# A change to a kernel

A Trainium2 kernel in raw Bass. Each change is traced through the code before it is run; then its result is given, and at the end why.

## The inputs

From the reference program:

~~~python
kernel_name = 'mk_decoder_preln_d1_seqx_r8_20c5a9'
~~~

The reference program's inputs, by name, type and shape:

~~~text
x: float32 [8, 128, 128]
ctx_1024: float32 [8, 128, 128]
L0_attn_Wq: float32 [128, 128]
L0_attn_Wk: float32 [128, 128]
L0_attn_Wv: float32 [128, 128]
L0_attn_Wo: float32 [128, 128]
L0_attn_log_c: float32 []
L0_attn_log_beta: float32 []
L0_xattn_igate_kernel: float32 [384, 4]
L0_xattn_igate_bias: float32 [4]
L0_xattn_fgate_kernel: float32 [384, 4]
L0_xattn_fgate_bias: float32 [4]
L0_xattn_outnorm_scale: float32 [128]
L0_ffn_router_w: float32 [8, 128]
L0_ffn_gate_w: float32 [8, 128, 256]
L0_ffn_gate_b: float32 [8, 256]
L0_ffn_up_w: float32 [8, 128, 256]
L0_ffn_up_b: float32 [8, 256]
L0_ffn_down_w: float32 [8, 256, 128]
L0_ffn_down_b: float32 [8, 128]
~~~

## The kernel

This version passes the check below. Parts that the changes do not touch are left out, as marked.

~~~python
import numpy as np
import concourse.bass as bass
from concourse import mybir
from contextlib import ExitStack
B, S, D = 8, 128, 128
NT = B * S
H, DH = 16, 8
XH, XD = 4, 32
E, F, FC = 8, 256, 2
CB = 4
NCH = B // CB
CT = CB * S
# ... lines 13 to 19 stand in the diff
          (22, 1): [("back", 0, 9)], (23, 1): [("late", 0), ("late", 1)], (24, 0): [("late", 2)],
          (24, 1): [("late", 3), ("late", 4), ("late", 5)], (25, 0): [("late", 6)],
          (25, 1): [("late", 7), ("late", 8)], (26, 1): [("late", 9), ("late", 10)], (27, 0): [("late", 11)],
          (27, 1): [("late", 12), ("late", 13), ("back", 1, 5)], (28, 1): [("back", 1, 6)],
          (29, 1): [("back", 1, 7)], (30, 1): [("back", 1, 8)], (36, 2): [("back", 1, 9)]}
PE_AT = {(13, 5): [("front", 0, 1), ("of_context", 0)], (14, 6): [("of_rows", 0)],
         (22, 1): [("back", 0, 8), ("outs", 6), ("back", 0, 9), ("outs", 7)], (28, 1): [("back", 1, 5)],
# ... lines 27 to 32 stand in the diff
NU = 2 * B
M0 = NU + 6
WS = 3
LOWS = 2 * NCH
# ... lines 37 to 42 stand in the diff
C_BLK = 128
C_CM = 256
C_NSEL = 320
C_COL = C_NSEL
(K_ONE, K_C, K_G1, K_G2, K_M3, K_M36, K_EPS, K_SEPS, K_R8, K_HALF, K_1, K_HEPS, K_EPSB) = range(13)
# ... lines 48 to 67 left out
def constants():
    c = np.zeros((128, C_TOT), np.float32)
    p = np.arange(128)
    d = p // 4 % DH
# ... lines 72 to 114 left out
def decoder_layer(nc, x, ctx, ctx_t, wq_t, wk_t, wv_t, wo_t, log_c, log_beta, gates_k, gates_b,
# ... lines 116 to 121 left out
    with es:
        def sb(name, shape, dt=fp32):
            return es.enter_context(nc.sbuf_tensor(name, shape, dt))
        def over(old, shape, dt=fp32, at=0):
            n = int(np.prod(shape[1:]))
            axes = " ".join("abcd"[:len(shape) - 1])
            flat = old[0:shape[0], at:at + n]
            flat = flat if dt == fp32 else flat.bitcast(dt)
            return flat.rearrange(f"p ({axes}) -> p {axes}", **dict(zip("abcd", shape[1:])))
        def sem(name):
            return es.enter_context(nc.semaphore(name))
        q_dram = nc.dram_tensor("q_split", [NP, 4, SLOTS, DH, 4, PT_], bf16, kind="Internal").ap()
        k_dram = nc.dram_tensor("k_split", [NP, SLOTS, 2, 2, DH, 4, PT_], bf16, kind="Internal").ap()
        n_dram = nc.dram_tensor("n_split", [NP, 2, 2, DH, 4, PT_], bf16, kind="Internal").ap()
# ... lines 136 to 139 left out
        headblk = cf[:, C_BLK:C_BLK + 128]
        col = lambda k, p=slice(0, 128): cf[p, C_COL + k:C_COL + k + 1]
# ... lines 142 to 153 left out
        vmean = sb("vmean", [128, NCH, CB, XH])
# ... lines 155 to 161 left out
        wgu = over(wgu_mem, [128, E, 2, F])
        gub = sb("gub", [128, 2, E * FC])
        db = sb("db", [E, D])
        bst = sb("bst", [128, 2, CB, 6])
        mv = sb("mv", [128, 2, CB, 2])
        rs = sb("rs", [128, 2, 5, CB])
# ... lines 168 to 174 stand in the diff
        w1 = over(wgu_mem, [128, 2, CT])
        wd = over(proj_mem, [128, E * FC, D])
        u0, u1 = (wgu_mem[:, n * CT:(n + 1) * CT].bitcast(bf16).rearrange("p (s t) -> p s t", s=2) for n in (2, 3))
        split_mem = sb("split_mem", [128, NCH * SLOTS * CT])
        split = [split_mem[:, n * SLOTS * CT:(n + 1) * SLOTS * CT].bitcast(bf16)
                 .rearrange("p (s n t) -> p s n t", s=2, n=SLOTS) for n in range(NCH)]
        ctxT = over(split_mem, [128, NT], at=2048)
        ksl = sb("ksl", [128, CT], bf16)
        nsl = sb("nsl", [128, NCH, CT], bf16)
        vab = sb("vab", [128, B, 2, 4, 72])
        sk_, sn_ = ([sb(f"{n}{k}", [128, 4 * PB, 2, S], bf16) for k in range(2)] for n in ("stk", "stn"))
        sq_ = [sb(f"stq{k}", [128, 4, PT_], bf16) for k in range(2)]
        dist_mem = sb("dist_mem", [128, 10 * UW])
        e2 = over(dist_mem, [128, 2, UW])
        l1 = over(dist_mem, [128, 2, UW], at=2 * UW)
        sqn = sb("sqn", [128, UW])
        wt = over(dist_mem, [128, 2, UW], at=4 * UW)
        da = over(dist_mem, [128, 2, UW], at=6 * UW)
        prod = over(dist_mem, [128, 2, UW], at=8 * UW)
# ... lines 194 to 202 left out
        pT = over(proj_mem, [128, 2, UW], at=4 * CT)
        o_sb = sb("o_sb", [128, H, DH + 1])
        o_rec = sb("o_rec", [128, H])
        o_n = sb("o_n", [128, PB, H, DH])
# ... lines 207 to 209 left out
        gpre = sb("gpre", [128, NCH, CB, 2 * XH])
        gf = sb("gf", [128, NCH, 4, CB * XH])
        runmax = sb("runmax", [80, NCH, S])
        tops = runmax[:, :, :].rearrange("p c s -> p (c s)").bitcast(bf16).rearrange("p (c s two) -> p c s two", c=NCH, two=2)[:, :, :, 1]
        rblk = sb("rblk", [80, XH, S], bf16)
        aT = sb("aT", [128, NCH, CB * XH])
        enm = sb("enm", [128, NCH, CB * XH])
        dT = over(split_mem, [128, 2, XH, S], at=4096)
        cT = over(split_mem, [128, 2, XH, S], at=5120)
        hs = over(split_mem, [128, CB, XH, XD + 1], at=3072)
        hden = sb("hden", [128, 5, CB * XH])
        hn = over(split_mem, [128, CB * XH, XD], at=6144)
        hq = over(split_mem, [128, CB * XH, XD], at=7168)
        hst = over(split_mem, [128, 8, CB * XH], at=3072 + CB * XH * (XD + 1))
# ... lines 224 to 229 left out
        wtsT = sb("wtsT", [E, CT])
        x3T = over(dist_mem, [128, NT])
# ... lines 232 to 235 left out
        sil = over(dist_mem, [128, 2, CT], at=3 * NT)
        hT = over(dist_mem, [128, 4, CT], at=4 * NT)
        yw = over(dist_mem, [128, CB, D], at=NT)
        P1 = es.enter_context(nc.psum_tensor("P1", [128, 2, 512], fp32))
        P2 = es.enter_context(nc.psum_tensor("P2", [128, 2, 512], fp32))
        P3 = es.enter_context(nc.psum_tensor("P3", [128, 2, 512], fp32))
# ... lines 242 to 248 stand in the diff
                 "x1_done gt_done causal_done nmT_full t_full pv_done oT_full wo_full g_full pre_done l1p_done "
                 "lf_done cs_full aT_done ar_full rm_done rx_done rt_full em_done enm_done ex_full dT_done cT_done hs_done hr_done lg_full "
                 "lg_done re_done rexp_done wts_done wT_full wT_done bias_full acc_done xhl_done w_ready "
                 "whi_done gu_full sil_done h_done y_full y_done added qk_full par_ln o_rec_done nm0_done nm1_done "
                 "qk2_full hh_full hvar_done xhi_done wg_done xblk_zero passed blk_done "
                 "zeroed zeroed_n v_spread").split()
        sm = {n: sem(n) for n in names}
# ... lines 256 to 261 stand in the diff
            def __init__(self, i, k):
                self.i, self.k = i, k
            def __add__(self, d):
                return At(self.i, self.k + d)
            def __sub__(self, d):
                return At(self.i, self.k - d)
            def there(self):
                return self.i is not None or 0 <= self.k < NU
            def n(self, more=0):
                v = self.k + more
                if self.i is None:
# ... lines 273 to 275 left out
            def batch(self, more=0):
                v = 2 * (self.k // 4) + (self.k % 2) + more
                if self.i is None:
# ... lines 279 to 283 left out
        def wait(eng, name, n):
            if n is None or (isinstance(n, int) and n <= 0):
                return
            eng.wait_ge(sm[name], n)
        def pass_waits(eng):
            eng.sem_inc(sm["passed"], 1)
        def steps(step, first, last):
            for s in range(first, last + 1):
# ... lines 292 to 299 left out
        NO = {(k, c): 2 * k + c for k in range(3) for c in range(NCH)}
        HG = (((0, 4),), ((0, 4),))
        MV = ("mv0_done", "mv1_done", "mv2_done")
        def chunk(t, c):
            return t[:, c * CB:(c + 1) * CB]
        def tok(t, c, b=None):
# ... lines 306 to 330 stand in the diff
                sp.dma_start(sn_[k][last, :, j, :], norms).then_inc(stack_in[k], 16)
        def joint_bank(t):
            return PO[:, 384:512] if t.k == NU - 1 else PM[:, 0:128]
        def top_bank(t):
            return P2[0:24, 1, 0:64] if t.k in (NU - 3, NU - 2, NU - 1) and t.i is None else PM[0:24, 0:64]
        def front_banks(c):
            return (P1[:, 0, :], P1[:, 1, :]) if c == 0 else (P3[:, 0, :], P3[:, 1, :])
        def rows_bank(c):
            return PM[:, :] if c == 0 else P3[:, 0, :]
        def exp_bank(m):
            return P1[:, m % 2, :] if m < CB else P3[:, 0, :]
        def qk_bank(m):
            return P2[:, 0, :] if m < CB else PM[:, :]
        def cross_bank(m):
            return (P2[:, 1, :], PM[:, :])[m % 2] if m < CB else P3[:, 1, :]
        def back_banks(c):
            return (P1[:, 0, :], P1[:, 1, :]) if c == 0 else (P3[:, 0, :], P3[:, 1, :])
        def router_banks(c):
            return (PO[:, :], PO[:, :]) if c == 0 else (P3[:, 0, :], P3[:, 1, :])
        def y_bank(z, b):
            if z < 2 * E - 1:
                return PO[:, b * D:(b + 1) * D]
            return (PM[:, 0:D], P3[:, 0, 0:D], P3[:, 1, 0:D], PO[:, 0:D])[b]
        @block.sync
        def _(sp):
# ... lines 356 to 358 left out
            sp.dma_start(wq_sb[:, :], wq_t).then_inc(sm["wqkv_in"], 16)
            sp.dma_start(wk_sb[:, :], wk_t).then_inc(sm["wqkv_in"], 16)
            sp.dma_start(wv_sb[:, :], wv_t).then_inc(sm["wqkv_in"], 16)
# ... lines 362 to 375 left out
            for k in range(2):
                for j in range(2):
                    ones = slice(j * HALF + 6 * DH + 3, j * HALF + 6 * DH + 6)
                    sp.dma_start(sn_[k][ones, :, j, :], stack_init).then_inc(sm["stack0"], 16)
            sp.wait_ge(sm["stack0"], 64)
            def store_q(n, done):
                sp.wait_ge(sm["qsplit_done"], n // 2 + 1)
                sp.wait_ge(sm["low_done"], n // 2 * 2 + 2)
                cols = slice(n % 2 * PT_, (n % 2 + 1) * PT_)
                for jk in range(4):
                    rows = slice(jk * 32, (jk + 1) * 32)
                    sp.dma_start(q_dram[n, jk].rearrange("s d g t -> (d g) s t"),
                                 split[n // 2][rows, 0, :, cols]).then_inc(done, 16)
            def store_kn(n, k_done, n_done=None):
                sp.wait_ge(sm["split_done"], n // 2 + 1)
                cols = slice(n % 2 * PT_, (n % 2 + 1) * PT_)
                sp.dma_start(k_dram[n].rearrange("s j k d g t -> (j k d g) s t"),
                             split[n // 2][:, 1, :, cols]).then_inc(k_done, 16)
                if n_done is None:
                    return
                sp.dma_start(n_dram[n].rearrange("j k d g t -> (j k d g) t"), nsl[:, n // 2, cols]).then_inc(n_done, 16)
            def next_stack(bp, k):
# ... lines 398 to 408 stand in the diff
            next_stack(1, 0)
            store_q(2, stored[2])
            store_kn(2, stored[2], stored[2])
            next_stack(1, 1)
            store_q(3, stored[3])
            store_kn(3, stored[3], stored[3])
# ... lines 415 to 421 left out
            for bp in range(3, NP):
                for k in range(2):
                    next_stack(bp, k)
# ... lines 425 to 437 left out
        def _(pool):
            link = linker(pool, "chain_p")
            pool.memset(eps_col[:, :], LN_EPS).then_inc(sm["init_done"], 1)
            for k in range(2):
                pool.memset(sn_[k][:, :, :, :].rearrange("p g j t -> p (g j t)").bitcast(fp32), 0.0).then_inc(sm["zeroed_n"], 1)
            link(pool.memset(vab[:, :, :, :, :], 0.0))
            for k in range(2):
                v4 = [vab[:, :, k, n, :].rearrange("p b (h n) -> p b h n", n=DH + 1) for n in range(4)]
# ... lines 446 to 452 left out
            pool.memset(ctx1[:, :, :, XD], 1.0).then_inc(sm["init_done"], 1)
# ... lines 454 to 457 left out
            for c in range(NCH):
                for s in range(2):
                    pool.wait_ge(sm["split_c"], 2 * c + s + 1)
                    first_mid, low = ((3, 5), (2, 0))[s]
                    pool.tensor_tensor(split[c][:, s, low, :], r1[:, s, :], split[c][:, s, first_mid, :],
                                       ALU.subtract).then_inc(sm["low_done"], 1)
            pool.wait_ge(sm["cf_in"], 16)
            def step(s):
                g = s - 1
                if g.there():
                    wait(pool, "dist_done", g.n(1))
                    row = dist[:, g.k % 4, :]
                    cm = cf[:, C_CM:C_CM + ST]
                    cm2 = cm.unsqueeze(1).broadcast_to([128, 2, ST])
                    ends = row[:, 256:512].rearrange("p (j n) -> p j n", j=2)[:, :, 64:128].rearrange("p j (q n) -> p j q n", q=2)
                    pool.tensor_tensor(ends, ends, cm.unsqueeze(1).unsqueeze(1).broadcast_to([128, 2, 2, ST]), ALU.add)
                    for strip in (3, 1):
                        end = strip_of(row, strip)[:, :, strip * ST:(strip + 1) * ST]
# ... lines 476 to 484 left out
            def blocks(c):
                pool.wait_ge(sm["xblk_zero"], 16 * (c + 1))
                pool.wait_ge(sm["xT_done"], NO[1, c] + 1)
                for h in range(XH):
                    r = slice(h * XD, (h + 1) * XD)
                    link(pool.tensor_copy(xblk[c][r, :, h, :], tok(xT, c)[r, :].rearrange("p (b s) -> p b s", b=CB)))
                pool.sem_inc(sm["blk_done"], 1)
            def centre(c):
                pool.wait_ge(sm["ctx_in"], 32)
                pool.wait_ge(sm["vmean_done"], c + 1)
# ... lines 495 to 501 stand in the diff
                    pool.tensor_copy(v4[1][0:96, :, :, 0:DH], v4[0][0:96, :, :, 0:DH])
                    last = pool.tensor_copy(v4[3][0:HALF, :, 0:8:2, 0:DH], v4[0][0:HALF, :, 0:8:2, 0:DH])
                last.then_inc(sm["v_spread"], 1)
            for s in range(-1, NU + 1):
# ... lines 506 to 511 left out
            def prepare(z):
# ... lines 513 to 520 left out
                pool.tensor_tensor(lo, w, hi, ALU.subtract).then_inc(sm["w_ready"], 1)
# ... lines 522 to 536 left out
        def _(act):
            link = linker(act, "chain_a")
            A = act.activation
            act.preload_act_table_set("natural_log_exp_and_others")
            def parameters():
                act.wait_ge(sm["cf_in"], 16)
                act.wait_ge(sm["par_in"], 32)
                link(A(par_w[:, 0, :], par[:, :], ACT.Abs))
                link(A(par_w[:, 1, :], par_w[:, 0, :], ACT.Exp, scale=-1.0))
                A(par_w[:, 2, :], par_w[:, 1, :], ACT.Ln, bias=col(K_1)).then_inc(sm["par_ln"], 1)
            def rstd_start(n, var, eps, done, before, store):
                act.wait_ge(sm[before], n)
                link(A(store[0], var, ACT.Ln, bias=eps))
                A(store[1], store[0], ACT.Exp, scale=-0.5).then_inc(sm[done], 1)
            def norm_rstd(k, c):
                n = NO[k, c]
                wait(act, "xn_done", CB * (n - 1))
                rstd_start(CB * (c + 1), mv[:, n % 2, :, 1], eps_col[:, :], "r0_done", MV[k],
                           (rs[:, n % 2, 0, :], rs[:, n % 2, 1, :]))
# ... lines 556 to 576 stand in the diff
                wait(act, "split_done", c)
                for s in range(2):
                    act.wait_ge(sm["nrm_full"], 2 * c + s + 1)
# ... lines 580 to 598 stand in the diff
                wait(act, "t_full", t.n(1))
                wait(act, "pv_done", t.n(-1))
                if t.k == 0:
                    act.wait_ge(sm["low_done"], LOWS)
                    act.wait_ge(sm["split_done"], LOWS // 2)
                A(pT[:, t.k % 2, :], P3f, ACT.Exp, scale=nbeta[:, :]).then_inc(sm["pT_done"], 1)
            def outputs(x):
                act.wait_ge(sm["oT_full"], x.batch(1))
                wait(act, "wo_full", x.batch())
                A(oT[:, :], joint_bank(x), ACT.Copy).then_inc(sm["oT_done"], 1)
            def log_product(s):
                wait(act, "prod_done", s.n(1))
                wait(act, "ds_done", s.n())
                A(lp[:, :], prod[:, s.k % 2, :], ACT.Ln, scale=16.0).then_inc(sm["lp_done"], 1)
            def tops_taken(t):
                wait(act, "nmT_full", t.n(1))
                wait(act, "t_full", t.n())
                A(shift[0:24, :], top_bank(t).bitcast(bf16), ACT.Copy).then_inc(sm["shift_done"], 1)
            def distance(s):
                wait(act, "lp_done", s.n(1))
                wait(act, "t_full", s.n(-3))
                A(dist[:, s.k % 4, :], lp[:, :], ACT.Exp, scale=0.5).then_inc(sm["ds_done"], 1)
            def step(s):
# ... lines 622 to 624 left out
                if u.there():
# ... lines 626 to 628 left out
                    A(e2[:, p, :], P1f, ACT.Relu).then_inc(sm["e2_done"], 1)
                if u.there():
                    wait(act, "e2_done", u.n(1))
                    wait(act, "da_done", u.n(-1))
                    A(l1[:, p, :], e2[:, p, :], ACT.Ln, scale=LN_SHIFT, bias=LN_SHIFT * ATT_EPS).then_inc(sm["l1_done"], 1)
# ... lines 634 to 640 left out
                if u.there():
                    wait(act, "n1_full", u.n(1))
                    wait(act, "wt_done", u.n())
                    A(sqn[:, :], P2f, ACT.Square, scale=8 ** -0.5, bias=8 ** -0.5).then_inc(sm["sqn_done"], 1)
# ... lines 645 to 648 left out
                if u.there():
                    wait(act, "sqn_done", u.n(1))
                    wait(act, "prod_done", u.n(-1))
                    A(wt[:, p, :], sqn[:, :], ACT.Square, bias=0.5).then_inc(sm["wt_done"], 1)
# ... lines 653 to 660 left out
            def front(c, k):
# ... lines 662 to 665 left out
                if k == 2:
                    act.wait_ge(sm["tr_full"], n + 1)
                    A(tok(xT, c), rows_bank(c), ACT.Copy).then_inc(sm["xT_done"], 1)
                if k == 3:
# ... lines 670 to 672 left out
                    A(f[0], f[0], ACT.Ln, bias=1.0).then_inc(sm["l1p_done"], 1)
                if k == 4:
                    act.wait_ge(sm["em_done"], c + 1)
                    A(enm[:, c, :], gf[:, c, 3, :], ACT.Exp, scale=-1.0).then_inc(sm["enm_done"], 1)
            def rows(m):
# ... lines 678 to 684 left out
            def outs(m):
                act.wait_ge(sm["hh_full"], m + 1)
                if m == CB:
                    act.wait_ge(sm["hvar_done"], 1)
                    act.wait_ge(sm["hn_done"], 1)
                heads = cross_bank(m)[:, 0:132].rearrange("p (h n) -> p h n", h=XH)
                A(hs[:, m % CB, :, :], heads, ACT.Copy)
                A(hq[:, m % CB * XH:(m % CB + 1) * XH, :], heads[:, :, 0:XD], ACT.Square).then_inc(sm["hs_done"], 1)
            def back(c, k):
# ... lines 694 to 699 left out
                if k == 6:
                    evacuate_xT(n, back_banks(c)[0], tok(x3T, c))
                    act.wait_ge(sm["xT_done"], n + 1)
                    A(tok(xhi, c), tok(x3T, c), ACT.Copy).then_inc(sm["xhi_done"], 1)
                if k == 7:
                    act.wait_ge(sm["re_done"], c + 1)
                    e = rt[:, 2, :, :] if c == 0 else PM[:, 228:388].rearrange("p (k b e) -> p k b e", b=CB, e=E)[:, 2, :, :]
                    A(e, rt[:, 1, :, :], ACT.Exp).then_inc(sm["rexp_done"], 1)
                if k == 8:
                    act.wait_ge(sm["wT_full"], c + 1)
                    wait(act, "bias_full", c)
                    A(wtsT[:, :], router_banks(c)[0][0:E, :], ACT.Copy).then_inc(sm["wT_done"], 1)
            def silu(z):
                for f in range(FC):
# ... lines 714 to 716 left out
                    A(sil[:, f, :], (P1, P2)[f][:, 0, :], ACT.Silu, bias=gub[:, 0, one:one + 1]).then_inc(sm["sil_done"], 1)
# ... lines 718 to 772 left out
        def _(dve):
# ... lines 774 to 776 left out
            V.memset(sk_[1][:, :, :, :], 0.0).then_inc(sm["zeroed"], 1)
# ... lines 778 to 791 left out
            def root_seed(var, eps, t, half, r):
# ... lines 793 to 796 left out
                link(V.tensor_scalar(r.bitcast(i32), t.bitcast(i32), -1, 0x5F3759DF, ALU.mult, ALU.add))
            def root_step(t, half, r, to=None):
                link(V.tensor_tensor(t, half, r, ALU.mult))
                link(V.tensor_tensor(t, t, r, ALU.mult))
                link(V.scalar_tensor_tensor(r if to is None else to, t, 1.5, r, ALU.add, ALU.mult))
# ... lines 802 to 808 left out
            def norm_rows(n, src, c):
                p = n % 2
                if n != NO[2, 1]:
                    dve.wait_ge(sm["r0_done"], n + 1)
                    refine(mv[:, p, :, 1], LN_EPS, rs[:, p, 1, :], rs[:, p, 2, :], rs[:, p, 4, :])
                wait(dve, "tr_full", n)
                for b in range(CB):
                    V.tensor_scalar(xn[:, b, :], src[:, c * CB + b, :], mv[:, p, b, 0:1], rs[:, p, 4, b:b + 1],
                                    ALU.subtract, ALU.mult).then_inc(sm["xn_done"], 1)
            for c in range(NCH):
# ... lines 819 to 824 left out
            V.tensor_copy(wg[:, 2 * XH:], cf[:, C_MEAN:C_MEAN + XH])
            V.tensor_tensor(wg[:, 0:2 * XH], wg_raw[:, 1, :], wg_raw[:, 2, :], ALU.add).then_inc(sm["wg_done"], 1)
            for c in range(NCH):
                for s in range(2):
# ... lines 829 to 837 stand in the diff
                    dve.wait_ge(sm["wn_done"], 2 * c + s + 1)
                    link(V.scalar_tensor_tensor(w1[:, s, :], u0[:, s, :], col(K_G1), wn[:, s, :], ALU.mult, ALU.add))
                    link(V.tensor_copy(u1[:, s, :], w1[:, s, :]))
                    dst = split[c][:, 0, 6, :] if s == 0 else ksl[:, :]
                    last = V.scalar_tensor_tensor(dst, u1[:, s, :], col(K_G2), w1[:, s, :], ALU.mult, ALU.add)
                    if s == 0:
                        last.then_inc(sm["qsplit_done"], 1)
                    else:
                        link(last)
                V.tensor_scalar(split[c][:, 1, 7, :], ksl[:, :], col(K_M3), None, ALU.mult)
                V.tensor_scalar(nsl[:, c, :], ksl[:, :], col(K_M36), None, ALU.mult).then_inc(sm["split_done"], 1)
            def at(s, place):
                stages = dict(front=front, back=back, stat=stat, late=late)
                for stage, *which in DVE_AT.get((s, place), ()):
                    stages[stage](*which)
            def taken(t):
# ... lines 854 to 857 left out
                o = PO[:, bl * 144:(bl + 1) * 144].rearrange("p (h n) -> p h n", n=DH + 1)
                V.tensor_copy(o_sb[:, :, :], o).then_inc(sm["o_copied"], 1)
            def inverted(t):
                dve.wait_ge(sm["o_copied"], t.batch(1))
                V.reciprocal(o_rec[:, :], o_sb[:, :, DH]).then_inc(sm["o_rec_done"], 1)
            def divided(t):
                dve.wait_ge(sm["o_rec_done"], t.batch(1))
                V.tensor_tensor(o_n[:, t.k % 2, :, :], o_sb[:, :, 0:DH],
                                o_rec[:, :].unsqueeze(2).broadcast_to([128, H, DH]), ALU.mult).then_inc(sm["o_done"], 1)
# ... lines 867 to 871 left out
            def far_argument(s):
# ... lines 873 to 876 left out
                V.scalar_tensor_tensor(da[:, p, :], l1[:, p, :], 2.0, P2f, ALU.mult, ALU.add).then_inc(sm["da_done"], 1)
# ... lines 878 to 883 left out
            def product(s):
# ... lines 885 to 887 left out
                V.scalar_tensor_tensor(prod[:, p, :], e2[:, p, :], ATT_EPS, wt[:, p, :], ALU.add,
                                       ALU.mult).then_inc(sm["prod_done"], 1)
# ... lines 890 to 895 left out
            def lowest(low, part):
# ... lines 897 to 904 left out
                if part == 1:
                    wait(dve, "nm0_done", low.n(1))
                    V.tensor_tensor(nm[:, low.k % 2, 1, :], nm[:, low.k % 2, 0, :], nm_top[:, low.k % 2, 0:8],
                                    ALU.subtract).then_inc(sm["nm1_done"], 1)
                if part == 2:
                    wait(dve, "nm1_done", low.n(1))
                    V.tensor_tensor(nm[:, low.k % 2, 2, :], nm[:, low.k % 2, 1, :], nm_top[:, low.k % 2, 8:16],
                                    ALU.subtract).then_inc(sm["nm_done"], 1)
# ... lines 913 to 951 left out
            def stat(b):
# ... lines 953 to 955 left out
                V.bn_aggr(mv[:, p, b % CB, :], bst[:, p, b % CB, :]).then_inc(sm["mv1_done"], 1)
            def front(c, k):
# ... lines 958 to 975 left out
                if k == 4:
                    dve.wait_ge(sm["l1p_done"], c + 1)
                    V.tensor_tensor(gf[:, c, 2, :], gf[:, c, 1, :], gf[:, c, 0, :], ALU.subtract).then_inc(sm["lf_done"], 1)
                if k == 5:
                    dve.wait_ge(sm["cs_full"], c + 1)
                    V.tensor_copy(gf[:, c, 1, :], G[:, 48:64])
                    V.tensor_tensor(aT[:, c, :].rearrange("p (b h) -> p b h", b=CB), gpre[:, c, :, 0:XH],
                                    G[:, 48:64].rearrange("p (b h) -> p b h", b=CB), ALU.subtract).then_inc(sm["aT_done"], 1)
                if k == 6:
# ... lines 985 to 987 left out
                    V.tensor_tensor_scan(runmax[0:CB * XH, c, :], R, one, -3e38, ALU.max, ALU.mult).then_inc(sm["rm_done"], 1)
# ... lines 989 to 994 left out
                    V.tensor_tensor(rblk[:, :, :], tops[:, c, :].unsqueeze(1).broadcast_to(full),
                                    cb[0:80, B_HEAD:B_HEAD + XH].unsqueeze(2).broadcast_to(full), ALU.mult).then_inc(sm["rx_done"], 1)
# ... lines 997 to 999 left out
            def rows(m):
# ... lines 1001 to 1003 left out
                V.scalar_tensor_tensor(cT[:, m % 2].rearrange("p h s -> p (h s)"), qk_bank(m), XD ** -0.5,
                                       dT[:, m % 2].rearrange("p h s -> p (h s)"), ALU.mult,
                                       ALU.mult).then_inc(sm["cT_done"], 1)
# ... lines 1007 to 1017 left out
            def denominator(c, g):
                den, st, gain = scratch(c)
                b0, b1, some, _ = group(c, g)
# ... lines 1021 to 1027 left out
            def variance(c, g):
                den, st, gain = scratch(c)
                b0, b1, some, _ = group(c, g)
                link(V.tensor_reduce(st[:, 5, some], hq[:, some, :], AX.X, ALU.add))
                link(V.scalar_tensor_tensor(st[:, 5, some], st[:, 5, some], 1.0 / XD, hden[:, 2, some], ALU.mult, ALU.mult))
                V.tensor_tensor(st[:, 2, some], st[:, 5, some], hden[:, 2, some], ALU.mult).then_inc(sm["hvar_done"], 1)
            def gained(c, g):
                den, st, gain = scratch(c)
                b0, b1, some, _ = group(c, g)
                dve.wait_ge(sm["hs_done"], CB * c + b1)
                V.tensor_tensor(gain[:, some, :].rearrange("p (b h) n -> p b h n", h=XH), hs[:, b0:b1, :, 0:XD],
                                scale_row[:, :].rearrange("p (h n) -> p h n", h=XH).unsqueeze(1).broadcast_to([128, b1 - b0, XH, XD]),
                                ALU.mult).then_inc(sm["hn_done"], 1)
            def head_root(c, g):
                b0, b1, some, _ = group(c, g)
# ... lines 1043 to 1048 left out
            def normed(c, g):
                den, st, gain = scratch(c)
                b0, b1, some, count = group(c, g)
                dve.wait_ge(sm["hn_done"], count)
                link(V.tensor_tensor(gain[:, some, :], gain[:, some, :],
                                     hst[:, 7, some].unsqueeze(2).broadcast_to([128, (b1 - b0) * XH, XD]), ALU.mult))
            def joined(c, g):
                den, st, gain = scratch(c)
                b0, b1, some, _ = group(c, g)
                t = slice(c * CB + b0, c * CB + b1)
                link(V.tensor_tensor(x2[:, t, :], x1[:, t, :], gain[:, some, :].rearrange("p (b h) n -> p b (h n)", h=XH), ALU.add))
            def second_stats(c, g):
                b0, b1, _, _ = group(c, g)
# ... lines 1062 to 1083 left out
            def late(k):
# ... lines 1085 to 1103 left out
                if k == 10:
                    dve.wait_ge(sm["mv2_done"], 2 * CB)
# ... lines 1106 to 1108 left out
            def back(c, k):
# ... lines 1110 to 1113 left out
                if k == 6:
                    dve.wait_ge(sm["xhi_done"], c + 1)
                    V.tensor_tensor(tok(xlo, c), tok(x3T, c), tok(xhi, c), ALU.subtract).then_inc(sm["xhl_done"], 1)
# ... lines 1117 to 1128 left out
                if k == 8:
# ... lines 1130 to 1141 left out
                    V.tensor_tensor(chunk(wts, c), route[4][:, :, :], rsum[:, 3, :].unsqueeze(2).broadcast_to(all_), ALU.mult).then_inc(sm["wts_done"], 1)
# ... lines 1143 to 1148 left out
            def hidden(z):
                for f in range(FC):
# ... lines 1151 to 1153 left out
                    V.scalar_tensor_tensor(hT[:, z % 2 * 2 + f, :], (P1, P2)[f][:, 1, :], gub[:, 1, one:one + 1],
                                           sil[:, f, :], ALU.add, ALU.mult).then_inc(sm["h_done"], 1)
# ... lines 1156 to 1175 left out
            def tail():
# ... lines 1177 to 1222 left out
                front(1, 6)
                head(0, 0, 0)
                front(1, 7)
                head(0, 0, 1)
                head(0, 0, 2)
                rows(4)
# ... lines 1229 to 1232 left out
                rows(5)
                back(0, 5)
                rows(6)
                back(0, 6)
                rows(7)
                back(0, 7)
                back(0, 8)
# ... lines 1240 to 1249 left out
        def _(pe):
            def mm(out_, lhsT, rhs, start=True, stop=True, **more):
                return nc.tensor.matmul(out_, lhsT, rhs, start=start, stop=stop, **more)
            def transpose_rows(n, P):
                for b in range(CB):
# ... lines 1255 to 1281 stand in the diff
            def scores(u, P, right, done):
                k, bl = u.k % 4 // 2, u.k % 2
                for strip in (3, 2, 1, 0):
                    for g in range(4):
                        q = sq_[k][:, g, bl * S + strip * ST:bl * S + (strip + 1) * ST]
# ... lines 1287 to 1295 stand in the diff
                    stages[stage](*which)
            def projected(t):
                pe.wait_ge(sm["oT_done"], t.batch(1))
                mm(joint_bank(t), oT[:, :], wo_sb[:, :]).then_inc(sm["wo_full"], 1)
            def values(t):
# ... lines 1301 to 1306 left out
                out_ = PO[:, bl * 144:(bl + 1) * 144]
                for g in range(4):
                    for n in (0, 2, 4, 1, 3):
                        w = pT[:, t.k % 2, n * S + g * ST:n * S + (g + 1) * ST]
                        first = 2 * (4 * k + g)
                        if n == 4:
                            last = mm(out_[ST:2 * ST, first * 9:first * 9 + 18], w, vab[:, b, k, 3, g * 18:(g + 1) * 18])
                            continue
                        for strip, j, _ in BLOCKS[n]:
                            of = {3: 0, 2: 1, 0: 2}[strip]
                            at_ = (first + j) * 9
                            last = mm(out_[strip * ST:(strip + 1) * ST, at_:at_ + 9], w,
                                      vab[:, b, k, of, (2 * g + j) * 9:(2 * g + j + 1) * 9])
                last.then_inc(sm["pv_done"], 1)
            def maxima(t):
                wait(pe, "nm_done", t.n(1))
                wait(pe, "shift_done", t.n())
                if t.k == NU - 4:
                    pe.wait_ge(sm["xT_done"], NO[1, 0] + 1)
# ... lines 1326 to 1328 left out
                    x_ = t - 3
                    if x_.ends_batch():
                        wait(pe, "x1_done", x_.batch(1))
                mm(top_bank(t).bitcast(bf16), nm_top[:, t.k % 2, :], ident_b,
                   is_transpose=True).then_inc(sm["nmT_full"], 1)
# ... lines 1334 to 1339 stand in the diff
                    strip, j, _ = block[0]
                    c1, c2 = B_SEL + 2 * strip + j, B_SEL2 + (n - 2) * S
                    pick = cb[:, c1:c1 + 1].to_broadcast([128, S]) if len(block) == 1 else cb[:, c2:c2 + S]
                    last = mm(to, pick, shift[:, :], start=False)
                last.then_inc(sm["t_full"], 1)
            def joined(t):
# ... lines 1346 to 1351 left out
                mm(joint_bank(t), o_n[:, t.k % 2, :, :].rearrange("p h n -> p (h n)"), ident, is_transpose=True).then_inc(sm["oT_full"], 1)
            def step(s):
                k_ = s.k
                u = s + 1
                if u.there():
# ... lines 1357 to 1370 stand in the diff
                if t.ends_batch():
                    projected(t)
                t = s - 3
                if t.there():
# ... lines 1375 to 1384 left out
            pe.wait_ge(sm["init_done"], 2)
# ... lines 1386 to 1388 left out
            def of_context(c):
# ... lines 1390 to 1392 left out
                for b in range(CB):
                    last = mm(G[:, b * 3 * XH:(b + 1) * 3 * XH], tok(ctxT, c, b), wg[:, :])
                last.then_inc(sm["gc_full"], 1)
            def of_rows(c):
                G = front_banks(c)[1]
                pe.wait_ge(sm["xT_done"], NO[1, c] + 1)
                if c == 1:
                    pe.wait_ge(sm["vmean_done"], c + 1)
                for b in range(CB):
                    last = mm(G[:, 96 + b * 2 * XH:96 + (b + 1) * 2 * XH], tok(xT, c, b), wg_raw[:, 0, :])
# ... lines 1403 to 1406 left out
            def front(c, k):
# ... lines 1408 to 1410 left out
                if k == 3:
                    pe.wait_ge(sm["lf_done"], c + 1)
                    mm(G[:, 48:64], tri[:, :], gf[:, c, 2, :]).then_inc(sm["cs_full"], 1)
                if k == 4:
                    pe.wait_ge(sm["aT_done"], c + 1)
                    mm(Z[0:CB * XH, 0:S], aT[:, c, :], ident, is_transpose=True).then_inc(sm["ar_full"], 1)
                if k == 5:
                    pe.wait_ge(sm["rm_done"], c + 1)
                    mm(G[:, 64:80], runmax[0:CB * XH, c, :], ident[0:CB * XH, 0:CB * XH], is_transpose=True).then_inc(sm["rt_full"], 1)
# ... lines 1420 to 1434 left out
            def qk(m):
# ... lines 1436 to 1443 left out
                mm(qk_bank(m), tok(ctxT, c, b), xblk[c][:, b].rearrange("p h s -> p (h s)")).then_inc(sm["qk2_full"], 1)
            def outs(m):
# ... lines 1446 to 1454 left out
            def back(c, k):
# ... lines 1456 to 1460 left out
                if k == 6:
                    pe.wait_ge(sm["xT_done"], NO[2, c] + 1)
# ... lines 1463 to 1478 left out
            def gate_up(z):
                c = z // E
                pe.wait_ge(sm["w_ready"], z + 1)
                if z == 0:
                    pe.wait_ge(sm["exp_in"], 48)
                    pe.wait_ge(sm["lg_done"], 1)
                    pe.wait_ge(sm["xT_done"], NO[2, 0] + 1)
# ... lines 1486 to 1608 left out
~~~

## The check

Each version is built for the chip and then run in the instruction-level simulator with its race detector on. The run must end, and the outputs must be finite and agree with the reference within bounds. A version can fail by a data race, a semaphore race, a deadlock, NaN or inf, wrong values, a read of memory that it has not written, or a refusal by the build. The simulator fills memory that was never written with NaN and refuses most reads of bytes that still belong to an earlier tile.

## Change 1, to the kernel above

~~~diff
--- before.py
+++ after.py
@@ -13,7 +13,7 @@
 PB = 2
 NP = B // PB
 PT_ = PB * S
-ACT_AT = {(13, 1): [("front", 0, 0)], (14, 2): [("front", 0, 2)], (22, 1): [("back", 0, 8), ("outs", 6)], (22, 2): [("outs", 7)],
+ACT_AT = {(0, 1): [("copy_values", 1, 0)], (1, 1): [("copy_values", 1, 1)], (13, 1): [("front", 0, 0)], (14, 2): [("front", 0, 2)], (22, 1): [("back", 0, 8), ("outs", 6)], (22, 2): [("outs", 7)],
           (28, 1): [("back", 1, 6)], (29, 2): [("back", 1, 7)], (32, 1): [("back", 1, 8)]}
 DVE_AT = {(9, 5): [("stat", 0)], (10, 4): [("stat", 1)], (12, 4): [("stat", 2)], (13, 3): [("stat", 3)],
           (13, 7): [("front", 0, 1)],
@@ -27,6 +27,7 @@
          (29, 1): [("back", 1, 6)], (32, 1): [("back", 1, 8)], (36, 2): [("back", 1, 9)]}
 POOL_BLOCKS = 1
 WAIT_BIAS = 13
+WARM_UP = (8, 1)
 WARM = (3, 5)
 LAST_STEP = 14
 HALF = S // 2
@@ -37,6 +38,7 @@
 UW = 640
 ST = S // 4
 SLOTS = 8
+EARLY_Q, EARLY_K = 6, 7
 LN_EPS, ATT_EPS, HEAD_EPS = 1e-5, 1e-8, 1e-6
 FAR = 1e30
 C_ID = 0
@@ -168,7 +170,6 @@
         xn = sb("xn", [128, CB, D])
         xT = sb("xT", [128, NT])
         proj_mem = sb("proj_mem", [128, 8 * CT])
-        qkf = over(proj_mem, [128, 2, CT])
         qk_sq = over(proj_mem, [128, 2, CT], at=2 * CT)
         wn = over(proj_mem, [128, 2, CT], at=4 * CT)
         r1 = over(proj_mem, [128, 2, CT], at=6 * CT)
@@ -242,7 +243,7 @@
         PO = es.enter_context(nc.psum_tensor("PO", [128, 512], fp32))
         PM = es.enter_context(nc.psum_tensor("PM", [128, 512], fp32))
         names = ("cf_in par_in cb_in wqkv_in misc_in ctx_in exp_in stack0 out_done qsplit_done "
-                 "q0_stored k0_stored hn_done mv0_done mv1_done mv2_done r0_done xn_done tr_full xT_done v_full nrm_full qkf_done "
+                 "q0_stored k0_stored hn_done mv0_done mv1_done mv2_done r0_done xn_done tr_full xT_done v_full nrm_full first_done "
                  "sq_done v_done wn_done split_b split_c split_done low_done centred vmean_done gc_full coef_done init_done chain_a "
                  "chain_d chain_p d2_full n1_full e2_done l1_done sqn_done wt_done lp_done ds_done pT_done "
                  "shift_done oT_done ge_done da_done sel_done prod_done dist_done nm_done o_copied o_done "
@@ -256,6 +257,7 @@
         x_in = [sem(f"x_in{c}") for c in range(NCH)]
         stored = [sem(f"stored{p}") for p in range(NP)]
         stack_in = [sem(f"stack_in{k}") for k in range(2)]
+        parts_in = [sem(f"parts_in{k}") for k in range(2)]
         P1f, P2f, P3f = (P[:, :, :].rearrange("p a n -> p (a n)")[:, 0:UW] for P in (P1, P2, P3))
         block = es.enter_context(nc.Block())
         class At:
@@ -306,25 +308,15 @@
             return t[:, c * CT:(c + 1) * CT] if b is None else t[:, c * CT + b * S:c * CT + (b + 1) * S]
         def wide(t, *shape):
             return t.broadcast_to(list(shape))
-        def load_stack(sp, bp, k, first=False):
+        def load_stack(sp, bp, k):
             n = bass.ds(bp, 1)
             half = [slice(j * HALF, (j + 1) * HALF) for j in range(2)]
-            if first:
-                for j in range(2):
-                    rows = slice((2 * j + k) * 32, (2 * j + k + 1) * 32)
-                    last = slice(j * HALF + HALF - DH, (j + 1) * HALF)
-                    sp.dma_start(sn_[k][last, :, j, :], nsl[rows, 0, 0:PT_].rearrange("p (b t) -> p b t", t=S)).then_inc(stack_in[k], 16)
-                sp.wait_ge(sm["q0_stored"], 64)
             for j in range(2):
                 q = q_dram[n, 2 * j + k].rearrange("a s d g t -> (a s d) (g t)")
                 sp.dma_start(sq_[k][half[j], :, :].rearrange("p g t -> p (g t)"), q).then_inc(stack_in[k], 16)
-            if first:
-                sp.wait_ge(sm["k0_stored"], 16)
             for j in range(2):
                 keys = k_dram[n, :, j, k].rearrange("a s d g (b t) -> (a s) d (g b) t", t=S)
                 sp.dma_start(sk_[k][half[j], :, j, :], keys).then_inc(stack_in[k], 16)
-            if first:
-                return
             for j in range(2):
                 last = slice(j * HALF + HALF - DH, (j + 1) * HALF)
                 norms = n_dram[n, j, k].rearrange("a d g (b t) -> (a d) (g b) t", t=S)
@@ -398,11 +390,49 @@
                 sp.wait_ge(sm["d2_full"], bp * 4 + (2 * k - 2))
                 sp.wait_ge(sm["n1_full"], bp * 4 + (2 * k - 2))
                 load_stack(sp, bp, k)
-            store_q(0, sm["q0_stored"])
-            store_kn(0, sm["k0_stored"])
+            def q_slot(k, slot):
+                for j in range(2):
+                    rows, to = slice((2 * j + k) * 32, (2 * j + k + 1) * 32), j * HALF + slot * DH
+                    sp.dma_start(sq_[k][to:to + DH, :, :], split[0][rows, 0, slot, 0:PT_]).then_inc(parts_in[k], 16)
+            def last_keys(k):
+                for j in range(2):
+                    rows = slice((2 * j + k) * 32, (2 * j + k + 1) * 32)
+                    last = slice(j * HALF + HALF - DH, (j + 1) * HALF)
+                    for t, row in ((sk_, split[0][rows, 1, SLOTS - 1, 0:PT_]), (sn_, nsl[rows, 0, 0:PT_])):
+                        sp.dma_start(t[k][last, :, j, :], row.rearrange("p (b t) -> p b t", t=S)).then_inc(parts_in[k], 16)
+            def early_queries(k):
+                for j in range(2):
+                    q = q_dram[0, 2 * j + k, 0:EARLY_Q].rearrange("s d g t -> (s d) (g t)")
+                    to = slice(j * HALF, j * HALF + EARLY_Q * DH)
+                    sp.dma_start(sq_[k][to, :, :].rearrange("p g t -> p (g t)"), q).then_inc(stack_in[k], 16)
+            def early_keys(k):
+                for j in range(2):
+                    keys = k_dram[0, 0:EARLY_K, j, k].rearrange("s d g (b t) -> s d (g b) t", t=S)
+                    to = slice(j * HALF, j * HALF + EARLY_K * DH)
+                    sp.dma_start(sk_[k][to, :, j, :], keys).then_inc(stack_in[k], 16)
+            sp.wait_ge(sm["low_done"], 1)
+            for jk in range(4):
+                rows = slice(jk * 32, (jk + 1) * 32)
+                sp.dma_start(q_dram[0, jk, 0:EARLY_Q].rearrange("s d g t -> (d g) s t"),
+                             split[0][rows, 0, 0:EARLY_Q, 0:PT_]).then_inc(sm["q0_stored"], 16)
+            for k in range(2):
+                q_slot(k, SLOTS - 1)
+            sp.wait_ge(sm["low_done"], 2)
+            sp.dma_start(k_dram[0, 0:EARLY_K].rearrange("s j k d g t -> (j k d g) s t"),
+                         split[0][:, 1, 0:EARLY_K, 0:PT_]).then_inc(sm["k0_stored"], 16)
+            sp.wait_ge(sm["q0_stored"], 64)
+            for k in range(2):
+                early_queries(k)
+            sp.wait_ge(sm["qsplit_done"], 1)
+            for k in range(2):
+                q_slot(k, EARLY_Q)
             sp.wait_ge(sm["zeroed"], 1)
-            for k in range(2):
-                load_stack(sp, 0, k, first=True)
+            sp.wait_ge(sm["k0_stored"], 16)
+            early_keys(0)
+            sp.wait_ge(sm["split_done"], 1)
+            last_keys(0)
+            early_keys(1)
+            last_keys(1)
             store_q(1, stored[1])
             store_kn(1, stored[1], stored[1])
             sp.wait_ge(stored[1], 96)
@@ -495,7 +525,7 @@
                 pool.tensor_tensor(chunk(ctx1, c)[:, :, :, 0:XD], chunk(ctx_sb, c).rearrange("p b (h d) -> p b h d", h=XH),
                                    vmean[:, c, :, :].unsqueeze(3).broadcast_to([128, CB, XH, XD]), ALU.add).then_inc(sm["centred"], 1)
             def spread(c):
-                pool.wait_ge(sm["v_done"], c + 1)
+                pool.wait_ge(sm["v_done"], 2 * c + 2)
                 rows = slice(c * CB, (c + 1) * CB)
                 for k in range(2):
                     v4 = [vab[:, rows, k, n, :].rearrange("p b (h n) -> p b h n", n=DH + 1) for n in range(4)]
@@ -556,21 +586,29 @@
             def evacuate_xT(n, src, dst):
                 act.wait_ge(sm["tr_full"], n + 1)
                 A(dst, src, ACT.Copy).then_inc(sm["xT_done"], 1)
+            def copy_values(c, k):
+                act.wait_ge(sm["v_full"], c + 1)
+                v4 = [vab[:, c * CB:(c + 1) * CB, k, n, :].rearrange("p b (h n) -> p b h n", n=DH + 1) for n in range(4)]
+                A(v4[0][:, :, :, 0:DH], P3[:, 0, :].rearrange("p (b k h n) -> p b k h n", b=CB, k=2, h=8)[:, :, k, :, :],
+                  ACT.Copy)
+                A(v4[2][96:128, :, :, 0:DH],
+                  PO[96:128, :].rearrange("p (b k h n) -> p b k h n", b=CB, k=2, h=8)[:, :, k, :, :], ACT.Copy)
+                A(v4[3][HALF:128, :, 1:8:2, 0:DH],
+                  P3[HALF:128, 1, 0:256].rearrange("p (b k h n) -> p b k h n", b=CB, k=2, h=4)[:, :, k, :, :],
+                  ACT.Copy).then_inc(sm["v_done"], 1)
             act.wait_ge(sm["init_done"], 1)
             norm_rstd(0, 0)
             parameters()
             evacuate_xT(NO[0, 0], PM[:, :], tok(xT, 0))
             norm_rstd(0, 1)
             for c in range(NCH):
-                wait(act, "split_b", 2 * c)
                 wait(act, "nrm_full", 2 * c)
                 for s in range(2):
                     act.wait_ge(sm["qk_full"], 2 * c + s + 1)
                     sign = 1.0 if s == 0 else -2.0
+                    A(qk_sq[:, s, :], P1[:, s, :], ACT.Square).then_inc(sm["sq_done"], 1)
                     A(split[c][:, s, 0:3, :] if s == 0 else split[c][:, s, 1:6:2, :],
-                      P1[:, s, :].unsqueeze(1).broadcast_to([128, 3, CT]), ACT.Copy, scale=sign)
-                    A(qkf[:, s, :], P1[:, s, :], ACT.Copy, scale=sign).then_inc(sm["qkf_done"], 1)
-                    A(qk_sq[:, s, :], P1[:, s, :], ACT.Square).then_inc(sm["sq_done"], 1)
+                      P1[:, s, :].unsqueeze(1).broadcast_to([128, 3, CT]), ACT.Copy, scale=sign).then_inc(sm["first_done"], 1)
                 if c == 0:
                     evacuate_xT(NO[0, 1], PM[:, :], tok(xT, 1))
                 act.wait_ge(sm["coef_done"], 1)
@@ -580,19 +618,12 @@
                     bias = {} if s == 0 else {"bias": col(K_C)}
                     A(u0[:, s, :], P2[:, s, :], ACT.Identity, scale=coef[:, :], **bias)
                     A(wn[:, s, :], P2[:, s, :], ACT.Identity, scale=coef[:, :], **bias).then_inc(sm["wn_done"], 1)
-                act.wait_ge(sm["v_full"], c + 1)
-                act.wait_ge(sm["init_done"], 2)
-                for k in range(2):
-                    v4 = [vab[:, c * CB:(c + 1) * CB, k, n, :].rearrange("p b (h n) -> p b h n", n=DH + 1) for n in range(4)]
-                    A(v4[0][:, :, :, 0:DH], P3[:, 0, :].rearrange("p (b k h n) -> p b k h n", b=CB, k=2, h=8)[:, :, k, :, :],
-                      ACT.Copy)
-                    A(v4[2][96:128, :, :, 0:DH],
-                      PO[96:128, :].rearrange("p (b k h n) -> p b k h n", b=CB, k=2, h=8)[:, :, k, :, :], ACT.Copy)
-                    last = A(v4[3][HALF:128, :, 1:8:2, 0:DH],
-                             P3[HALF:128, 1, 0:256].rearrange("p (b k h n) -> p b k h n", b=CB, k=2, h=4)[:, :, k, :, :], ACT.Copy)
-                last.then_inc(sm["v_done"], 1)
+                if c == 0:
+                    act.wait_ge(sm["init_done"], 2)
+                    for k in range(2):
+                        copy_values(c, k)
             def at(s, place):
-                stages = dict(front=front, outs=outs, back=back)
+                stages = dict(front=front, outs=outs, back=back, copy_values=copy_values)
                 for stage, *which in ACT_AT.get((s, place), ()):
                     stages[stage](*which)
             def exponent(t):
@@ -829,9 +860,10 @@
                     sp_ = split[c][:, s]
                     first = sp_[:, s, :]
                     mid = sp_[:, 3:5, :] if s == 0 else sp_[:, 2:5:2, :]
-                    dve.wait_ge(sm["qkf_done"], 2 * c + s + 1)
+                    dve.wait_ge(sm["first_done"], 2 * c + s + 1)
                     wait(dve, "low_done", 2 * c)
-                    V.tensor_tensor(r1[:, s, :], qkf[:, s, :], first, ALU.subtract).then_inc(sm["split_b"], 1)
+                    V.scalar_tensor_tensor(r1[:, s, :], P1[:, s, :], 1.0 if s == 0 else -2.0, first, ALU.mult,
+                                           ALU.subtract).then_inc(sm["split_b"], 1)
                     dve.wait_ge(sm["split_b"], 2 * c + s + 1)
                     V.tensor_copy(mid, r1[:, s, :].unsqueeze(1).broadcast_to([128, 2, CT])).then_inc(sm["split_c"], 1)
                 for s in range(2):
@@ -1255,27 +1287,34 @@
                     pe.wait_ge(sm["xn_done"], CB * n + b + 1)
                     last = mm(P[:, b * S:(b + 1) * S], xn[:, b, :], ident, is_transpose=True)
                 last.then_inc(sm["tr_full"], 1)
+            def warm_up(n):
+                for _ in range(n):
+                    mm(PO[:, :], sk_[0][:, 0, 0, :], sk_[1][:, 0:2, :, :].rearrange("p g j t -> p (g j t)"))
+            pe.wait_ge(sm["zeroed"], 1)
+            warm_up(WARM_UP[0])
             pe.wait_ge(sm["cf_in"], 16)
-            pe.wait_ge(sm["wqkv_in"], 48)
             others = wv_sb[:, :].rearrange("p (m q n) -> p m q n", m=8, q=2)[:, :, 1, :]
             for c in range(NCH):
                 if c == 0:
                     transpose_rows(NO[0, 0], PM)
+                    warm_up(WARM_UP[1])
+                    pe.wait_ge(sm["wqkv_in"], 48)
                 pe.wait_ge(sm["xT_done"], NO[0, c] + 1)
                 for s, w in enumerate((wq_sb, wk_sb)):
                     wait(pe, "sq_done", 2 * c)
+                    wait(pe, "split_b", 2 * c)
                     mm(P1[:, s, :], w[:, :], tok(xT, c)).then_inc(sm["qk_full"], 1)
                 if c == 0:
                     transpose_rows(NO[0, 1], PM)
-                wait(pe, "v_done", c)
+                wait(pe, "wn_done", 2 * c)
+                for s in range(2):
+                    pe.wait_ge(sm["sq_done"], 2 * c + s + 1)
+                    mm(P2[:, s, :], headblk, qk_sq[:, s, :]).then_inc(sm["nrm_full"], 1)
+                wait(pe, "v_done", 2 * c)
                 for b in range(CB):
                     mm(P3[:, 0, b * S:(b + 1) * S], tok(xT, c, b), wv_sb[:, :])
                 for b in range(CB):
                     mm(P3[HALF:128, 1, b * 64:(b + 1) * 64], tok(xT, c, b)[:, 0:HALF], others)
-                wait(pe, "wn_done", 2 * c)
-                for s in range(2):
-                    pe.wait_ge(sm["sq_done"], 2 * c + s + 1)
-                    mm(P2[:, s, :], headblk, qk_sq[:, s, :]).then_inc(sm["nrm_full"], 1)
                 for b in range(CB):
                     last = mm(PO[96:128, b * S:(b + 1) * S], tok(xT, c, b)[:, 0:ST], wv_sb[:, :])
                 last.then_inc(sm["v_full"], 1)
@@ -1287,9 +1326,8 @@
                         keys = right[k][:, g * PB + bl, :, 0:(strip + 1) * ST]
                         last = mm(strip_of(P[g * ST:(g + 1) * ST, :], strip), q, keys)
                 last.then_inc(sm[done], 1)
-            def pair_count(u, each):
-                m = (u.k // 4 + 1) * each
-                return m if u.i is None else u.i * each + m
+            def pair_count(u):
+                return 64 + u.k // 4 * 96
             def at(s, place):
                 stages = dict(front=front, of_context=of_context, of_rows=of_rows, outs=outs, back=back)
                 for stage, *which in PE_AT.get((s, place), ()):
@@ -1334,6 +1372,8 @@
             def turned(t):
                 wait(pe, "shift_done", t.n(1))
                 wait(pe, "pT_done", t.n())
+                if t.k == 0:
+                    pe.wait_ge(sm["v_done"], 2 * NCH)
                 for n, block in enumerate(BLOCKS):
                     to = P3f[:, n * S:(n + 1) * S]
                     mm(to, dist[:, t.k % 4, n * S:(n + 1) * S], ident, stop=False, is_transpose=True)
@@ -1357,14 +1397,20 @@
                     wait(pe, "sel_done", u.n())
                     wait(pe, "wn_done", 4)
                     k = u.k % 4 // 2
-                    pe.wait_ge(stack_in[k], pair_count(u, 96))
+                    pe.wait_ge(stack_in[k], pair_count(u))
+                    if u.k < 4:
+                        pe.wait_ge(parts_in[k], 128)
                     pass_waits(pe)
                     scores(u, P2f, sn_, "n1_full")
                 u = s + 2
                 if u.there():
                     wait(pe, "e2_done", u.n())
+                    if u.k == 0:
+                        pe.wait_ge(sm["split_b"], LOWS)
                     k = u.k % 4 // 2
-                    pe.wait_ge(stack_in[k], pair_count(u, 96))
+                    pe.wait_ge(stack_in[k], pair_count(u))
+                    if u.k < 4:
+                        pe.wait_ge(parts_in[k], 128)
                     pass_waits(pe)
                     scores(u, P1f, sk_, "d2_full")
                 t = s - 5
~~~

### Trace

1. Hunks in order.
- ACT_AT adds `copy_values` (1,0) at (0,1) and (1,1) at (1,1).
- `WARM_UP = (8, 1)`; `EARLY_Q, EARLY_K = 6, 7`.
- `qkf` removed; semaphore `qkf_done` becomes `first_done`; two semaphores `parts_in` added.
- `load_stack` loses `first`. Pair 0 now goes through `q_slot`, `last_keys`, `early_queries` and `early_keys`.
- Pool `spread` waits `v_done >= 2c+2`.
- ACT: Square precedes the split copy, the `split_b` wait goes, and the value copies become `copy_values`, with chunk 1 postponed.
- DVE: r1 is computed from P1 directly.
- PE: warm-up matmuls into PO, norms ahead of values, new waits on `split_b` and `v_done`, and `pair_count` of 64 + 96 per pair.

2. Warm-up. Stationary `sk_[0][:, 0, 0, :]` is [128,128] bf16. Moving `sk_[1][:, 0:2, :, :]` is 2*2*128 = 512 bf16 columns. The output is 512 fp32, one bank. Are the bytes written? The increment sits on `V.memset(sk_[1])`; the memset of `sk_[0]` is in lines left out. Both stacks are block diagonal (only `[half[j], :, j, :]` is loaded), and `sp` loaded both behind the same `zeroed >= 1`, so both had to be zero by that point. PO is next written by PE itself with start=True, and nobody reads it before `v_full`. DMA into sk_ waits on `low_done`, which follows `split_c`, `first_done` and `qk_full`, a later matmul. The Trainium skill's TensorE page has matmuls completing in program order, so the warm-up reads are over.

3. P1, c=0. ACT waits `qk_full` 1, squares P1[:,0], copies three slots, and sets `first_done` to 1. DVE waits 1, then reads P1[:,0] with in1 = `first` in SBUF: one PSUM input, which is legal. Could ACT be in the same bank at that moment? It has moved to P1[:,1], a different 2 KiB bank. At s=1 the roles repeat with `first_done` 2. `first` is `sp_[:, 1, :]`, among ACT's slots 1,3,5. The factor -2.0 matches ACT's scale, so the residue is the same number as before.

4. c=1 on P1. PE waits `sq_done >= 2` and `split_b >= 2`. The Square no longer comes last on ACT, so `sq_done` alone would leave the split copy open. `split_b` 2 implies `first_done` 2, and closes both the ACT and the DVE read. After c=1, `scores(u, P1f, ...)` at u.k == 0 waits `split_b >= LOWS` = 4, the full count of 2*NCH. P2 still has `wn_done` 4.

5. The removed ACT wait `split_b 2c` guarded qkf, which is gone. qk_sq is guarded by `nrm_full 2c`, still present. r1 reuse is guarded by `low_done 2c`. Columns 0 to 2*CT of proj_mem lose an early user only; pT at 4*CT covers wn and part of r1, and `exponent` waits `low_done` and `split_done` at t.k == 0.

6. PE/ACT cycle for the preamble. PE c=0: qk (1,2), transposes, norms (`nrm_full` 2), values (`v_full` 1). ACT c=0: qk, xT, coefficients, `wn_done` 2, then `init_done` 2, then `copy_values(0,0)` and `(0,1)`, giving `v_done` 2. PE c=1: `xT_done` 2, `sq_done` 2, `split_b` 2, qk; `wn_done` 2, norms; `v_done` 2, values; `v_full` 2. ACT c=1 needs `nrm_full` 2, `qk_full` 3 and 4, `split_done` 1, `nrm_full` 3 and 4. Everything it needs precedes PE's `v_done` wait or is met by then. No cycle.

7. Postponed values. P3 and PO chunk 1 remain live until ACT steps 0 and 1. Which PE write comes first? `turned(t)` writes P3f, and at t.k == 0 waits `v_done >= 2 * NCH` = 4. The increments number 2 + 2 = 4. `values` writes PO and needs pT from that turned result, so it is behind too. `scores` touches P1 and P2, top_bank and joint_bank PM early on. Does ACT reach step 1 without turned(0)? An exponent for t=0 follows distance, minima and turned; PE runs such work several steps behind u, so ACT's step 1 should not need it. The exact ACT positions are in lines left out.

8. Pool `spread(1)` now waits for 4. Its call position is left out. The printed part of Pool's `step` works on g = s-1 after `dist_done`, so ACT's scores side through step 1 asks nothing visible of Pool. vab rows of c=0 and c=1 are disjoint, and `spread(0)` waits 2, both k copies. The vab memset is behind `init_done >= 2` for ACT before any copy; the step copies come later on that queue.

9. Early DRAM stores. `low_done >= 1`: q slots 0-2 (ACT), 3-4 (mid), 5 (low, `first_mid, low = (3,5)`). EARLY_Q = 6 takes exactly 0..5. `low_done >= 2`: k slots 1,3,5 first, 2,4 mid, 0 low; EARLY_K = 7 also takes 6. Q slot 7 and k slot 6 have no writer in the printed lines. The algebra pairs q slot 6 (query norm) with k slot 6, and q slot 7 with k slot 7, so both look like constants set up front; their writer is in lines left out and not settled. Q slot 6 is sent after `qsplit_done >= 1`; k slot 7 and nsl after `split_done >= 1`.

10. Shapes. `early_queries`: 6*8 = 48 rows of 1024 onto partitions j*64 to j*64+48. `q_slot`: slots 6 and 7 fill rows 48..55 and 56..63. Its 32 x 256 source in (d g) order equals 8 x 4 x 256, the same re-cut used by the former nsl load. `early_keys`: 7*8 = 56 rows; `last_keys` fills 56..63 of sk_ and the norms of sn_. Source partitions step in dim 0 only. `k_dram[0, 0:7]` merges (j k d g), contiguous.

11. DRAM read after write: `q0_stored` 4*16 = 64, waited at 64 before `early_queries`; `k0_stored` 16 waited before `early_keys`. That meets the DMA page's rule that a full completion count, not the queue, orders dependent DMAs. `zeroed` precedes the sk_ loads.

12. Counts. parts_in[k]: q_slot 2 + 2, last_keys 4, so 8*16 = 128, matching the wait. stack_in[k]: 2 + 2 = 64 for pair 0, and load_stack adds 6*16 = 96. u.k=0 gives 64, u.k=4 gives 160, u.k=15 gives 64+288 = 352. All are full totals, so no partial fill can satisfy them; pair 1 loads wait for `d2_full` and `n1_full` 2 (k=0) or 4 (k=1). `pair_count` ignores u.i: is a hardware loop in use? The stage tables key steps 0 to 36 and `steps` runs a Python range, so the static case holds.

13. Weighing. Riskiest are the P1 read by DVE, closed by `wait(pe, "split_b", 2 * c)` with `split_b >= LOWS`, and the late value copies, closed by `v_done >= 2 * NCH` in `turned`. What stays open is hidden placement: the constant slots and Pool's `spread(1)`. No printed line gives a failure; the forecast is a pass.

Verdict before the run: it passes the check (chance of passing: 80 in 100).

### Result

The version passed the check. It also gave the right result on a Trainium2 chip.

## Why change 1 passed

A near version failed with a data race:

~~~text
PsumBankConflict: PSUM bank conflict (core 0): DVE READ(P1) and the earlier Activation READ(P1) both use PSUM bank 0, partitions 0-31, and nothing orders them: the earlier instruction is Activation instruction #10 and engine DVE is only synchronized with Activation instructions through #9.
Prior Instruction I-542 : ACT Activation out=[dt.float32@proj_mem_set+1024:[[4096, 128], [1, 512]]] in=[dt.float32@P1_set:[[1024, 128], [1, 512]], 0, 1, 0] func=ActivationFunctionType.Square  update:S[sq_done]++1
[cut]
~~~

From that version to this one:

~~~diff
--- before.py
+++ after.py
@@ -607,7 +607,7 @@
                     act.wait_ge(sm["qk_full"], 2 * c + s + 1)
                     sign = 1.0 if s == 0 else -2.0
+                    A(qk_sq[:, s, :], P1[:, s, :], ACT.Square).then_inc(sm["sq_done"], 1)
                     A(split[c][:, s, 0:3, :] if s == 0 else split[c][:, s, 1:6:2, :],
                       P1[:, s, :].unsqueeze(1).broadcast_to([128, 3, CT]), ACT.Copy, scale=sign).then_inc(sm["first_done"], 1)
-                    A(qk_sq[:, s, :], P1[:, s, :], ACT.Square).then_inc(sm["sq_done"], 1)
                 if c == 0:
                     evacuate_xT(NO[0, 1], PM[:, :], tok(xT, 1))
~~~

The riskiest new access is DVE's `scalar_tensor_tensor` reading `P1[:, s, :]` directly, where the old code read the SBUF copy `qkf`. Of ACT's semaphores it waits only for `first_done` there, yet ACT reads that bank twice. The `Square` into `qk_sq` is now issued first, and the split copy after it carries `.then_inc(sm["first_done"], 1)`. Both ACT reads therefore stand at or before the signalled instruction, and ACT then moves to the other bank.

In the near version the `Square` followed the increment. The message names that `Square` read of P1 bank 0, Activation instruction #10, while DVE was synchronized only through #9; #9 is likely the split copy.

The deciding rule comes from the message and the Trainium skill's PSUM page: two engines may not use one bank and quadrant unordered, two reads included. The message counts synchronization by ACT's program position. The skill calls ACT's queue strict FIFO, though it states completion in program order only for matmuls.

In the kernel before the change DVE did not read P1 here, so a trailing `Square` was harmless to it. Reuse in the second chunk is held by `wait(pe, "split_b", 2 * c)`, and the first distance scores by `split_b` at `LOWS`.

The trace in hindsight. The forecast was right. Step 3 decided it: it lists ACT as squaring first, then copying, then raising `first_done`, and asks whether ACT is still in the bank. It does not spell out that this order alone closes the hazard. Step 4 adds the reuse of P1. The recounts hold: 64 + 288 = 352 for `stack_in`, 8*16 = 128 for `parts_in`, 2 + 2 = 4 for `v_done`.

Steps 2, 7, 8, 9 and 12 leaned on left-out lines or inference: the `sk_[0]` memset, ACT's positions, the place of `spread(1)`, the writers of q slot 7 and k slot 6, and the static loop. The pass shows no failure from any of them in the run.

To carry over. When a consumer is changed to read a PSUM bank directly instead of an SBUF copy, list every other engine's access to that bank and quadrant, reads too, and check that each is ordered either before the consumer's read (for example issued on its engine at or before the compute instruction whose semaphore increment the consumer awaits) or behind it (as `split_b` holds the reuse of P1 here).
